# A change to a kernel

A Trainium2 kernel in raw Bass. Each change is traced through the code before it is run; then its result is given, and at the end why.

## The inputs

From the reference program:

~~~python
kernel_name = 'mk_adaln_d2_jaxref_r4_621a87'
~~~

The reference program's inputs, by name, type and shape:

~~~text
L0_attn_x: float32 [4, 1024, 256]
L0_attn_W_in: float32 [256, 1024]
L0_attn_conv_w: float32 [512, 4]
L0_attn_conv_b: float32 [512]
L0_attn_W_x: float32 [512, 33]
L0_attn_dt_w: float32 [512]
L0_attn_dt_b: float32 [512]
L0_attn_A_log: float32 [512, 16]
L0_attn_D: float32 [512]
L0_attn_W_out: float32 [512, 256]
L0_ffn_Wr: float32 [256, 8]
L0_ffn_W1: float32 [8, 256, 384]
L0_ffn_W2: float32 [8, 384, 256]
L0_ffn_W3: float32 [8, 256, 384]
L0_c: float32 [4, 256]
L0_wmod: float32 [256, 1536]
L1_attn_Wqkv: float32 [3072, 256]
L1_attn_Wo: float32 [256, 1024]
L1_ffn_gate_w: float32 [16, 256]
L1_ffn_w1: float32 [16, 256, 512]
L1_ffn_w2: float32 [16, 512, 256]
L1_c: float32 [4, 256]
L1_wmod: float32 [256, 1536]
~~~

## The kernel

This version passes the check below. Parts that the changes do not touch are left out, as marked.

~~~python
from contextlib import ExitStack
import numpy as np
import concourse.bass as bass
from concourse import mybir
ALU = mybir.AluOpType
ACT = mybir.ActivationFunctionType
F32 = mybir.dt.float32
U32, I32 = mybir.dt.uint32, mybir.dt.int32
AX_X = mybir.AxisListType.X
P = 128
B, T, E = 4, 1024, 256
TILES = B * T // P
TPB = T // P
KE = E // P
EPS_LN = 1e-5
DI, NS, DC = 512, 16, 4
MD = DI // P
CH = 512
CPB = T // CH
CT = CH // P
# ... lines 21 to 23 left out
RING_B = 2
EXPERTS0, H0 = 8, 384
# ... lines 26 to 37 stand in the diff
    pass
class Semaphores:
    def __init__(self, nc, prefix):
        self.nc, self.prefix, self.taken = nc, prefix, []
    def __enter__(self):
        return self
    def __call__(self, name):
        self.taken.append(self.nc.alloc_semaphore(self.prefix + name))
        return self.taken[-1]
    def __exit__(self, *failure):
        if not any(failure):
            self.nc.clear_and_free_semaphores(self.taken)
            self.nc.all_engine_barrier()
def link_on(eng, sem):
    count = [0]
    def link(ins):
        count[0] += 1
        ins.then_inc(sem, 1)
        eng.wait_ge(sem, count[0])
# ... lines 57 to 90 left out
def phase_mamba(nc, d, sh):
    with ExitStack() as ctx:
        sb = lambda name, shape: ctx.enter_context(nc.sbuf_tensor(name, shape, F32))
        ps = lambda name, shape: ctx.enter_context(nc.psum_tensor(name, shape, F32))
        sem = ctx.enter_context(Semaphores(nc, "ss_"))
        CHUNKS, HALVES, GH = B * CPB, MD // 2, NS // 2
        HS, GS = 2 * NS, 4
        GC = HALVES * GH
        OWN = (1, 5)
        PE_GROUPS = (0, 2, 3, 1, 4, 6, 5, 7)
        OTHER = tuple(g for g in range(GH) if g not in OWN)
        NO, NV = len(OWN), len(OTHER)
        RING_DA, RING_DBX, RING_H, RING_B, RING_C = 4, 3, 6, 2, 3
# ... lines 104 to 122 left out
        y_ps = [ps(f"y_ps{i}", [P, CH]) for i in range(2)]
# ... lines 124 to 129 left out
        mod_rows = own_h[0:6 * B].rearrange("p n m t -> p (n m t)")[:, 0:2 * E].rearrange("p (l e) -> p l e", l=2)
# ... lines 131 to 140 left out
        S = {n: sem(n) for n in names}
        b_loaded = [sem(f"b_loaded{i}") for i in range(RING_B)]
        c_loaded = [sem(f"c_loaded{i}") for i in range(RING_C)]
        x_in = [sem(f"x_in{i}") for i in range(6)]
        wmod_in, small_in, main_in, z_in = [sem("wmod_in0"), sem("wmod_in1")], sem("small_in"), sem("main_in"), sem("z_in")
        block = ctx.enter_context(nc.Block())
# ... lines 147 to 161 left out
        zeros_over = lambda tiles: sh.zeros[:].rearrange("p (o e) -> p o e", o=1).broadcast_to([P, tiles, E])
        @block.sync
        def _(sp):
# ... lines 165 to 174 left out
            def load_c(c, hf, g):
# ... lines 176 to 182 left out
                        sp.wait_ge(S["hc_ready"], hc_at(bc, bh * HS + bg * GS + GS - 1) + 1)
                if hf == 0 and g == 0:
# ... lines 185 to 194 stand in the diff
            xt = token_tiles(d["L0_attn_x"])
            w_in = d["L0_attn_W_in"].rearrange("(k p) f -> p k f", p=P)
            sp.dma_start(c_t[:], d["cT"]).then_inc(S["c_in"], 16)
            sp.dma_start(sh.x[:, 0:CT], xt[:, 0:CT]).then_inc(x_in[0], 16)
# ... lines 199 to 216 left out
            sp.dma_start(d["mod_rows"].rearrange("l j b e -> (j b) l e"), mod_rows).then_inc(S["mod_stored"], 16)
# ... lines 218 to 224 stand in the diff
                    hf, g = i // GH, i % GH
                    if i == GC - 2 and c + 1 < CHUNKS:
                        store_rows(c + 1)
                    if i + 1 < GC:
                        if c or i:
                            load_b(c, (i + 1) // GH, (i + 1) % GH)
                    elif c + 1 < CHUNKS:
# ... lines 232 to 242 stand in the diff
                pe.wait_ge(wmod_in[l], 16)
# ... lines 244 to 497 left out
                nc.scalar.copy(sh.x[:, tile:tile + 2, :], proj_ps[pair][:].rearrange("p (i e) -> p i e", i=2)).then_inc(S["out_added"], 1)
# ... lines 499 to 660 left out
                nc.vector.scalar_tensor_tensor(out=var, in0=var, scalar=1.0 / E, in1=dif, op0=ALU.mult, op1=ALU.add).then_inc(S["var_ready"], 1)
# ... lines 662 to 777 left out
def phase_route(nc, d, sh):
    NE = EXPERTS0
    RT = 4
    with ExitStack() as ctx:
        sb = lambda name, shape, dt=F32: ctx.enter_context(nc.sbuf_tensor(f"rt_{name}", shape, dt))
        ps = lambda name, shape: ctx.enter_context(nc.psum_tensor(f"rt_{name}", shape, F32))
        sem = ctx.enter_context(Semaphores(nc, "rt_"))
# ... lines 785 to 791 stand in the diff
        cand = sb("cand", [P, TILES, NE])
        rank = sb("rank", [P, TILES, NE])
        mask = sb("mask", [P, 2, TILES, NE])
        both = sb("both", [P, TILES, NE])
        iota_e = sb("iota_e", [P, TILES, NE])
        top = sb("top", [P, 2, TILES])
        idx = sb("idx", [P, TILES])
# ... lines 799 to 802 left out
        before = sb("before", [P, NE, TILES])
# ... lines 804 to 807 left out
        offs = sb("offs", [P, NE])
# ... lines 809 to 823 stand in the diff
        def _(sp):
            load_mods(sp, d, sh, 0, 1, mods_in)
            sp.dma_start(gate_w[:], d["L0_ffn_Wr"].rearrange("(k p) n -> p k n", p=P)).then_inc(gate_in, 16)
# ... lines 827 to 837 stand in the diff
            nc.gpsimd.memset(ones[:], 1.0).then_inc(pool_chain, 1)
            pool.wait_ge(pool_chain, 2)
            nc.gpsimd.affine_select(out=tri[:], in_=tri[:], compare_op=ALU.is_gt, fill=0.0, base=0, pattern=[[1, P]],
                                    channel_multiplier=-1).then_inc(consts_ready, 1)
            nc.gpsimd.iota(iota_e[:], pattern=[[0, TILES], [1, NE]], base=0, channel_multiplier=0,
                           allow_small_or_imprecise_dtypes=True).then_inc(consts_ready, 1)
            nc.gpsimd.memset(run_on[:], 1.0).then_inc(pool_chain, 1)
            pool.wait_ge(pool_chain, 3)
# ... lines 846 to 859 stand in the diff
            nc.scalar.activation(sh.var[:], sh.var[:], ACT.Sqrt).then_inc(std_ready, 1)
            with act.Fori(0, B) as b:
                for j in range(TPB):
                    act.wait_ge(row_turned, b * TPB + j + 1 + TPB)
                    act.wait_ge(logits_done, b * TPB + j + 1)
                    nc.scalar.copy(h_tr[:, j % RT], turned[j % RT][:]).then_inc(turn_copied, 1)
                act.wait_ge(logits_done, b * TPB + TPB + RT)
                nc.scalar.copy(logits[:, bass.ds(b * TPB, TPB), :], logit_ps[:]).then_inc(logits_copied, 1)
            act.wait_ge(logits_copied, B + 1)
            act.sem_inc(score_ready, 1)
            act.wait_ge(gap_ready, 1)
            nc.scalar.activation(sh.weight[:, 1], sh.weight[:, 1], ACT.Exp).then_inc(exp_ready, 1)
        @block.tensor
        def _(pe):
# ... lines 874 to 901 left out
            pe.wait_ge(masks_ready, 1)
# ... lines 903 to 908 stand in the diff
            finish_stats(nc, dve, link, sh, var_ready, std_ready)
            dve.wait_ge(mods_in, 16)
            def row_free(b, j):
                dve.wait_ge(row_turned, b * TPB + j + 1)
                if j % CT == 0:
                    dve.wait_ge(rows_copied[j // CT], b * 16 + 1)
# ... lines 915 to 933 stand in the diff
            link(nc.vector.tensor_tensor_scan(flat(before[:]), flat(run_on[:]), flat(total[:]), 0.0, ALU.mult, ALU.add))
            link(nc.vector.tensor_copy(count[:], before[:, :, TILES - 1]))
# ... lines 936 to 946 left out
            link(nc.vector.tensor_copy(sh.owner_i[:], owner[:]))
            link(nc.vector.tensor_tensor(cand[:], rank[:], offs[:].rearrange("p (o e) -> p o e", o=1).broadcast_to([P, TILES, NE]), ALU.add))
# ... lines 949 to 959 stand in the diff
        sb = lambda name, shape: ctx.enter_context(nc.sbuf_tensor(f"e0_{name}", shape, F32))
# ... lines 961 to 987 stand in the diff
                body(TILES0 - U + r, r, LOOPS - 1)
        exists = lambda j: not isinstance(j, int) or 0 <= j < TILES0
        early = lambda j, n: isinstance(j, int) and j < n
# ... lines 991 to 1015 stand in the diff
                pe.wait_ge(x_in[r], q * 16 + 16)
                if not early(j, 1):
                    pe.wait_ge(x_copied, j)
# ... lines 1019 to 1046 left out
            def body(j, r, q):
                hidden(j, r)
                if exists(j - 1):
                    turn_p(j - 1, (r - 1) % U)
                if exists(j + 1):
                    turn_x(j + 1, (r + 1) % U, q + (r + 1) // U)
                if exists(j - 2):
                    output(j - 2, (r - 2) % U)
# ... lines 1055 to 1061 left out
        def _(act):
            def copy_x(j, r):
# ... lines 1064 to 1066 left out
                nc.scalar.copy(xt[:, r % 2], x_ps[:]).then_inc(x_copied, 1)
            def silu(j, r):
                act.wait_ge(h_done, j + 1)
# ... lines 1070 to 1092 stand in the diff
                dve.wait_ge(p_turned, j + 1)
                if not early(j, 2):
                    dve.wait_ge(y_done, j - 1)
                nc.vector.tensor_copy(pt[:, r % 2], p_ps[:]).then_inc(p_copied, 1)
            def multiply(j, r):
                dve.wait_ge(silu_done, j + 1)
# ... lines 1099 to 1110 stand in the diff
    with ExitStack() as ctx:
        sb = lambda name, shape: ctx.enter_context(nc.sbuf_tensor(f"e1_{name}", shape, F32))
        ps = lambda name, shape: ctx.enter_context(nc.psum_tensor(f"e1_{name}", shape, F32))
        sem = ctx.enter_context(Semaphores(nc, "e1_"))
        w1 = sb("w1", [P, 2, KE, F1])
        w2 = sb("w2", [P, 2, MF1, E])
        xs = sb("xs", [P, 2, S1, E])
        xt = sb("xt", [P, KE, CAP1])
        hid = sb("hid", [P, MF1, CAP1])
        ys = sb("ys", [P, 2, S1, E])
        x_ps = [ps(f"x_ps{i}", [P, KE, P]) for i in range(2)]
        h_ps = [ps(f"h_ps{i}", [P, HALF]) for i in range(4)]
        y_ps = [ps(f"y_ps{i}", [P, E]) for i in range(2)]
        w1_in, w2_in, x_in, y_out = ([sem(f"{n}{i}") for i in range(2)] for n in ("w1_in", "w2_in", "x_in", "y_out"))
        mods_in = sem("mods_in")
        x_turned, x_copied, h_done, h_act, y_done, y_copied = (sem(n) for n in "x_turned x_copied h_done h_act y_done y_copied".split())
        block = ctx.enter_context(nc.Block())
# ... lines 1128 to 1136 left out
        exists = lambda e: not isinstance(e, int) or e < EXPERTS1
        early = lambda e, n: isinstance(e, int) and e < n
# ... lines 1139 to 1141 left out
            def load(e, r, q):
                if not early(e, 2):
                    sp.wait_ge(x_turned, (e - 1) * S1)
                sp.dma_start(xs[:, r], d["slots1"][bass.ds(e * CAP1, CAP1), :].rearrange("(t p) f -> p t f", p=P)).then_inc(x_in[r], 16)
                if not early(e, 2):
                    sp.wait_ge(y_done, (e - 1) * S1)
                one = bass.ds(e, 1)
                sp.dma_start(w1[:, r], d["L1_ffn_w1"][one].rearrange("o (k p) f -> p (o k) f", p=P)).then_inc(w1_in[r], 16)
                sp.dma_start(w2[:, r], d["L1_ffn_w2"][one].rearrange("o (m p) f -> p (o m) f", p=P)).then_inc(w2_in[r], 16)
            def body(e, r, q):
                sp.wait_ge(y_copied, (e + 1) * S1)
                sp.dma_start(d["outs1"][bass.ds(e * CAP1, CAP1), :].rearrange("(t p) f -> p t f", p=P), ys[:, r]).then_inc(y_out[r], 16)
                if exists(e + 2):
                    load(e + 2, r, q + 1)
# ... lines 1156 to 1192 left out
            def body(e, r, q):
                hidden(e, r, q)
                for t in range(S1):
                    if exists(e + 1):
                        turn_x(e + 1, 1 - r, q + r, t)
                    output(e, r, q, t)
# ... lines 1199 to 1202 left out
        def _(act):
            def body(e, r, q):
                for n in range(NH):
                    m, part = n // 2, n % 2
                    act.wait_ge(h_done, e * NH + n + 1)
                    if n == 0 and not early(e, 1):
                        act.wait_ge(y_done, e * S1)
                    nc.scalar.activation(hid[:, m, part * HALF:(part + 1) * HALF], h_ps[n % 4][:], ACT.Gelu).then_inc(h_act, 1)
            experts(act, body)
# ... lines 1212 to 1218 left out
            def body(e, r, q):
                for t in range(S1):
                    if exists(e + 1):
                        copy_x(e + 1, 1 - r, t)
                    dve.wait_ge(y_done, e * S1 + t + 1)
                    if t == 0 and not early(e, 2):
                        dve.wait_ge(y_out[r], q * 16)
                    nc.vector.tensor_copy(ys[:, r, t, :], y_ps[(r + t) % 2][:]).then_inc(y_copied, 1)
# ... lines 1227 to 1230 left out
    R = 4
    with ExitStack() as ctx:
        sb = lambda name, shape: ctx.enter_context(nc.sbuf_tensor(f"cb_{name}", shape, F32))
        sem = ctx.enter_context(Semaphores(nc, "cb_"))
        y = sb("y", [P, R, 2, E])
        tmp = sb("tmp", [P, 2, E])
        gathered = [sem(f"gathered{r}") for r in range(R)]
        x_ready, chain = sem("x_ready"), sem("chain")
        out_stored = sem("out_stored")
        block = ctx.enter_context(nc.Block())
        @block.gpsimd
        def _(pool):
            for i in range(TILES):
                if i >= R:
                    pool.wait_ge(x_ready, i - R + 1)
                for k in range(2):
                    nc.gpsimd.indirect_dma_start(out=y[:, i % R, k, :], out_offset=None, in_=d["outs1"],
                                                 in_offset=bass.IndirectOffsetOnAxis(ap=sh.slot_of[:, k, i:i + 1], axis=0)
                                                 ).then_inc(gathered[i % R], 16)
        @block.vector
        def _(dve):
            with dve.Fori(0, B) as b:
                for j in range(TPB):
                    tile, r, t = b * TPB + j, j % R, tmp[:, j % 2, :]
                    dve.wait_ge(gathered[r], b * (32 * TPB // R) + 32 * (j // R + 1))
                    nc.vector.tensor_scalar(t, y[:, r, 0, :], sh.weight[:, 0, bass.ds(tile, 1)], None, ALU.mult).then_inc(chain, 1)
                    dve.wait_ge(chain, tile * 3 + 1)
                    nc.vector.scalar_tensor_tensor(out=t, in0=y[:, r, 1, :], scalar=sh.weight[:, 1, bass.ds(tile, 1)], in1=t,
                                                   op0=ALU.mult, op1=ALU.add).then_inc(chain, 1)
                    dve.wait_ge(chain, tile * 3 + 2)
                    nc.vector.tensor_tensor(t, t, sh.mods[:, 2, b, :], ALU.mult).then_inc(chain, 1)
                    dve.wait_ge(chain, tile * 3 + 3)
                    nc.vector.tensor_tensor(sh.x[:, tile, :], sh.x[:, tile, :], t, ALU.add).then_inc(x_ready, 1)
        @block.sync
        def _(sp):
            out = token_tiles(d["out"])
            parts = TILES // CT
            for i in range(parts):
                sp.wait_ge(x_ready, (i + 1) * CT)
                sp.dma_start(out[:, i * CT:(i + 1) * CT], sh.x[:, i * CT:(i + 1) * CT]).then_inc(out_stored, 16)
            sp.wait_ge(out_stored, 16 * parts)
def phase_attention(nc, d, sh):
    R = 2
# ... lines 1274 to 1276 left out
    PAIRS, NE = TPB // 2, EXPERTS1
    PIECES = 3 * CPB
    with ExitStack() as ctx:
        sb = lambda name, shape: ctx.enter_context(nc.sbuf_tensor(f"at_{name}", shape, F32))
        ps = lambda name, shape: ctx.enter_context(nc.psum_tensor(f"at_{name}", shape, F32))
        sem = ctx.enter_context(Semaphores(nc, "at_"))
# ... lines 1283 to 1291 stand in the diff
        v = sb("v", [P, 2, TPB, DH])
# ... lines 1293 to 1307 left out
        chances, cand, rank, both, iota_e, scores = (sb(n, [P, TPB, NE]) for n in "chances cand rank both iota_e scores".split())
        mask = sb("mask", [P, 2, TPB, NE])
        run_on, plus, before = (sb(n, [P, NE, TPB]) for n in "run_on plus before".split())
# ... lines 1311 to 1320 stand in the diff
        block = ctx.enter_context(nc.Block())
        ADD = tuple(1 + 3 * j for j in range(TPB))
# ... lines 1323 to 1327 left out
        def batches(eng, body):
            body(0, True, False)
            with eng.Fori(1, B - 1) as b:
                body(b, False, False)
# ... lines 1332 to 1354 stand in the diff
                                    pattern=[[-1, P]], channel_multiplier=1).then_inc(S["later_set"], 1)
# ... lines 1356 to 1367 left out
            def scatter(rb):
                pool.wait_ge(S["slots_ready"], rb + 1)
                for j in range(TPB):
                    i = rb * TPB + j
                    for k in range(2):
# ... lines 1373 to 1381 stand in the diff
                    pool.sem_inc(S["rows_left"], 1)
            scatter(B - 1)
            pool.wait_ge(S["scattered"], 2 * TILES * 16)
# ... lines 1385 to 1392 left out
            pe.sem_inc(S["row_turned"], 4)
# ... lines 1394 to 1420 left out
                nc.tensor.matmul(qk_ps[:, TPB * NE:2 * TPB * NE], ones[:], both[:], start=True, stop=True).then_inc(S["ranked"], 1)
# ... lines 1422 to 1576 left out
                chance(B - 1, pair)
# ... lines 1578 to 1595 stand in the diff
                stat = lambda i: sh.stats[:, at, i]
                mean, dif, var = sh.mean[:, at], sh.dif[:, at], sh.var[:, at]
                count = [0]
                def link(ins):
                    count[0] += 1
                    ins.then_inc(S[f"stats{which}_chain"], 1)
                    dve.wait_ge(S[f"stats{which}_chain"], nb * STATS_OPS + count[0])
# ... lines 1603 to 1621 left out
                dve.wait_ge(S["r_half_ready"], tile + 1)
# ... lines 1623 to 1647 left out
                    v.tensor_tensor(both[:], mask[:, 0], mask[:, 1], ALU.add).then_inc(S["masks_ready"], 1)
# ... lines 1649 to 1671 left out
                v.tensor_copy(sh.slot_of[:, :, bass.ds(rb * TPB, TPB)], slot[:]).then_inc(S["slots_ready"], 1)
# ... lines 1673 to 1681 left out
            def normalise_rows(nb, j):
# ... lines 1683 to 1685 left out
                dve.wait_ge(S["row_turned"], tile + 1)
                nc.vector.scalar_tensor_tensor(out=rows[:, j % 4, :], in0=sh.x[:, tile, :], scalar=sh.mean[:, bass.ds(tile, 1)],
                                               in1=sh.mods[:, 1, nb, :], op0=ALU.subtract, op1=ALU.mult).then_inc(S["half_ready"], 1)
# ... lines 1689 to 1699 stand in the diff
            dve.wait_ge(S["route_in"], 32)
            dve.wait_ge(S["consts_ready"], 9)
            dve.wait_ge(S["later_set"], 2)
            def batch(b, first_batch, last_batch):
# ... lines 1704 to 1736 left out
                for n in range(N + 4):
                    if n >= 4:
# ... lines 1739 to 1745 stand in the diff
                            invert(b + 1)
# ... lines 1747 to 1769 left out
                    nc.vector.tensor_tensor(gated[:, t % 2, :], bank(t)[:, 0:E], sh.mods[:, 2, b, :], ALU.mult).then_inc(S["out_added"], 1)
                    dve.wait_ge(S["out_added"], tile + 2)
                    nc.vector.tensor_tensor(sh.x[:, tile, :], sh.x[:, tile, :], gated[:, t % 2, :], ALU.add).then_inc(S["chain"], 1)
                    dve.wait_ge(S["chain"], tile + 1)
                    nc.vector.bn_stats(sh.stats[:, tile, :], sh.x[:, tile, :]).then_inc(S["stats2_in"], 1)
# ... lines 1775 to 1784 left out
def program(nc, d):
    sh = Shared()
    with ExitStack() as ctx:
        sb = lambda name, shape, dt=F32: ctx.enter_context(nc.sbuf_tensor(name, shape, dt))
        sh.x = sb("x", [P, TILES, E])
        sh.mods = sb("mods", [P, 3, B, E])
        sh.ident = sb("ident", [P, P])
        sh.stats = sb("stats", [P, TILES, 6])
# ... lines 1793 to 1799 stand in the diff
            sh.w_in = sl("w_in", [P, KE, 2 * DI])
            sh.w_out = sl("w_out", [P, MD, E])
            sh.w_x = sl("w_x", [P, MD, 1 + 2 * NS])
            sh.w_delta = sl("w_delta", [P, MD, P])
# ... lines 1804 to 1814 stand in the diff
            phase_route(nc, d, sh)
# ... lines 1816 to 1820 left out
          "L0_ffn_Wr", "L0_ffn_W1", "L0_ffn_W2", "L0_ffn_W3", "L1_ffn_w1", "L1_ffn_w2"]
# ... lines 1822 to 1829 stand in the diff
def lay_out(inputs):
# ... lines 1831 to 1848 left out
    for n, shape in _SCRATCH.items():
# ... lines 1850 to 1859 left out
~~~

## The check

Each version is built for the chip and then run in the instruction-level simulator with its race detector on. The run must end, and the outputs must be finite and agree with the reference within bounds. A version can fail by a data race, a semaphore race, a deadlock, NaN or inf, wrong values, a read of memory that it has not written, or a refusal by the build. The simulator fills memory that was never written with NaN and refuses most reads of bytes that still belong to an earlier tile. The race detector takes semaphore waits and drains, with what follows from them, as order. Queue order serves between TensorE's matmuls and transposes, except in the row-tile case below; on another engine it does not order a compute instruction's write after an earlier compute instruction's read, whatever the distance. It also counts as data races, when nothing orders them, two engines on one PSUM bank and 32-partition quadrant, reads included; two matmuls from different row tiles of one tiling mode into one bank and quadrant; and two Pool instructions in which different Q7 cores both read or both write the same 16 partitions, the cores being counted from each operand's start partition. A wait on an engine's compute instruction covers its earlier compute instructions. Most reads of SBUF or PSUM bytes last written under another tensor's name are refused, padding included.

## Change 1, to the kernel above

~~~diff
--- before.py
+++ after.py
@@ -26,12 +26,14 @@
 MH0 = H0 // P
 SLOTS0 = 2 * B * T + EXPERTS0 * P
 TILES0 = SLOTS0 // P
+META = 4
+ROW = E + META
 HEADS, DH = 8, 128
 EXPERTS1, F1 = 16, 512
 MF1 = F1 // P
 CAP1 = int(1.25 * B * T * 2 / EXPERTS1)
 SLOTS1 = EXPERTS1 * CAP1 + P
-FILL0, FILL1 = TILES0 // (B * CPB), EXPERTS1 * CAP1 // P // (B * CPB)
+FILL1 = EXPERTS1 * CAP1 // P // (B * CPB)
 def token_tiles(ap):
     return ap.rearrange("b (j p) e -> p (b j) e", p=P)
 class Shared:
@@ -185,10 +187,13 @@
                     sp.wait_ge(S["bc_stored"], c * 16 + 16)
                 sp.dma_start(c_all[:, at % RING_C], d["bc_rows"][c, NS + 2 * g:NS + 2 * g + 2].partition_broadcast(P)).then_inc(c_loaded[at % RING_C], 16)
             def fill(c, g):
-                rows, n, tiles = (d["slots0"], g, 3) if g < FILL0 // 3 else (d["slots1"], g - FILL0 // 3, 2)
-                first_row = c * ((FILL0 if g < FILL0 // 3 else FILL1) * P) + n * tiles * P
-                part = rows[first_row:first_row + tiles * P, :].rearrange("(a p) e -> p a e", p=P)
-                sp.dma_start(part, zeros_over(tiles)).then_inc(S["filled"], 16)
+                first_row = c * (FILL1 * P) + g * 2 * P
+                part = d["slots1"][first_row:first_row + 2 * P, :].rearrange("(a p) e -> p a e", p=P)
+                sp.dma_start(part, zeros_over(2)).then_inc(S["filled"], 16)
+            def store_x(c):
+                sp.wait_ge(S["out_added"], (c + 1) * 2)
+                rows = d["sums0"][c * CH:(c + 1) * CH, :].rearrange("(j p) e -> p j e", p=P)
+                sp.dma_start(rows, sh.x[:, c * CT:(c + 1) * CT]).then_inc(sh.x_stored, 16)
             def load_w(b):
                 sp.wait_ge(S["out_done"], b * CPB * 2)
                 sp.dma_start(sh.w_out[:], d["L0_attn_W_out"].rearrange("(k p) f -> p k f", p=P)).then_inc(S["w_loaded"], 16)
@@ -218,7 +223,7 @@
             sp.wait_ge(S["mod_stored"], 16)
             sp.dma_start(sh.mods[:, 2], d["mod_rows"][0, 2].partition_broadcast(P)).then_inc(S["g_in"], 16)
             sp.wait_ge(S["zeros_set"], 1)
-            for rows in (d["slots1"][FILL1 * P * CHUNKS:], d["outs1"][EXPERTS1 * CAP1:]):
+            for rows in (d["slots1"][FILL1 * P * CHUNKS:], d["outs1"][EXPERTS1 * CAP1:], d["sums0"][B * T:]):
                 sp.dma_start(rows.rearrange("(a p) e -> p a e", p=P), zeros_over(rows.shape[0] // P)).then_inc(S["filled"], 16)
             for c in range(CHUNKS):
                 for i in range(GC):
@@ -232,11 +237,14 @@
                         load_b(c + 1, 0, 0)
                     if c or i:
                         load_c(c, hf, g)
-                    if i % 2:
+                    if i % 2 and i // 2 < FILL1 // 2:
                         fill(c, i // 2)
+                    if c and i == GC - 3:
+                        store_x(c - 1)
                     if i == 5 and c and c % CPB == 0:
                         load_w(c // CPB)
-            sp.wait_ge(S["filled"], 16 * (GH * CHUNKS + 2))
+            sp.wait_ge(S["filled"], 16 * (FILL1 // 2 * CHUNKS + 3))
+            store_x(CHUNKS - 1)
         @block.tensor
         def _(pe):
             def mod_product(l):
@@ -785,7 +793,12 @@
         gate_w = sb("gate_w", [P, KE, NE])
         half = sb("half", [P, 4, E])
         row8 = sb("row8", [P, TPB, E])
-        h_rows = sb("h_rows", [P, TILES, E])
+        meta, token, spare = sb("meta", [P, TILES, META]), sb("token", [P, TILES]), sb("spare", [P, 1])
+        lane, block_at = sb("lane", [P, P]), sb("block_at", [P, TILES0])
+        hot_lane, hot_block = sb("hot_lane", [P, 2, 2, TPB, P]), sb("hot_block", [P, 2, 2, TPB, TILES0])
+        slot_i = sb("slot_i", [P, 2, TILES], I32)
+        lane_of, block_of = sb("lane_of", [P, 2, TILES]), sb("block_of", [P, 2, TILES])
+        held, empty = sb("held", [P, TILES0]), sb("empty", [P, TILES0])
         h_tr = sb("h_tr", [P, RT, KE, P])
         logits = sb("logits", [P, TILES, NE])
         scores = sb("scores", [P, TILES, NE])
@@ -809,15 +822,17 @@
         slot = sb("slot", [P, 2, TILES])
         wsum = sb("wsum", [P, TILES])
         tiles_at = sb("tiles_at", [P, TILES0])
-        owner = sb("owner", [P, TILES0])
+        owner = sh.owner
         turned = [ps(f"turned{i}", [P, KE, P]) for i in range(RT)]
         logit_ps = ps("logit_ps", [P, TPB, NE])
         tri_ps, tot_ps = ps("tri_ps", [P, TILES, NE]), ps("tot_ps", [P, TILES, NE])
+        held_ps = ps("held_ps", [P, TILES0])
         (mods_in, gate_in, var_ready, std_ready, chain, half_ready, row_ready, row_turned, turn_copied, logits_done,
-         logits_copied, consts_ready, score_ready, masks_ready, ranked, gap_ready, exp_ready, slots_ready, scattered, pool_chain) = (
+         logits_copied, consts_ready, score_ready, masks_ready, ranked, gap_ready, exp_ready, meta_ready, meta_stored, lane_hot, block_hot, held_done,
+         pool_chain) = (
             sem(n) for n in ("mods_in gate_in var_ready std_ready chain half_ready row_ready row_turned turn_copied logits_done "
                              "logits_copied consts_ready score_ready masks_ready ranked gap_ready exp_ready "
-                             "slots_ready scattered pool_chain").split())
+                             "meta_ready meta_stored lane_hot block_hot held_done pool_chain").split())
         rows_copied = [sem(f"rows_copied{th}") for th in range(CPB)]
         block = ctx.enter_context(nc.Block())
         @block.sync
@@ -827,11 +842,18 @@
             with sp.Fori(0, B) as b:
                 for th in range(CPB):
                     sp.wait_ge(row_ready, b * TPB + (th + 1) * CT + 4)
-                    sp.dma_start(h_rows[:, bass.ds(b * TPB + th * CT, CT), :], row8[:, th * CT:(th + 1) * CT, :]).then_inc(rows_copied[th], 16)
+                    rows = d["rows0"][bass.ds(b * T + th * CH, CH), 0:E].rearrange("(j p) e -> p j e", p=P)
+                    sp.dma_start(rows, row8[:, th * CT:(th + 1) * CT, :]).then_inc(rows_copied[th], 16)
             for e in range(EXPERTS0):
                 for i, name in enumerate(("L0_ffn_W1", "L0_ffn_W3")):
                     sp.dma_start(sh.w13[:, e, i], d[name][e].rearrange("(k p) f -> p k f", p=P)).then_inc(sh.e0_w_in, 16)
                 sp.dma_start(sh.w2_0[:, e], d["L0_ffn_W2"][e].rearrange("(m p) f -> p m f", p=P)).then_inc(sh.e0_w_in, 16)
+            sp.wait_ge(meta_ready, 1)
+            with nc.allow_non_contiguous_dma(reason="four numbers a row"):
+                sp.dma_start(d["rows0"][:, E:].rearrange("(t p) c -> p t c", p=P), meta[:]).then_inc(meta_stored, 16)
+            for th in range(CPB):
+                sp.wait_ge(rows_copied[th], 16 * B + 1)
+            sp.wait_ge(meta_stored, 16)
         @block.gpsimd
         def _(pool):
             nc.gpsimd.memset(tri[:], 1.0).then_inc(pool_chain, 1)
@@ -846,14 +868,14 @@
             nc.gpsimd.memset(run_on[:, :, 0:1], 0.0).then_inc(consts_ready, 1)
             nc.gpsimd.iota(tiles_at[:], pattern=[[P, TILES0]], base=0, channel_multiplier=0,
                            allow_small_or_imprecise_dtypes=True).then_inc(consts_ready, 1)
-            pool.wait_ge(slots_ready, 1)
-            for th in range(CPB):
-                pool.wait_ge(rows_copied[th], 16 * B + 1)
-            for i in range(TILES):
-                for k in range(2):
-                    nc.gpsimd.indirect_dma_start(out=d["slots0"], out_offset=bass.IndirectOffsetOnAxis(ap=sh.slot_of[:, k, i:i + 1], axis=0),
-                                                 in_=h_rows[:, i, :], in_offset=None).then_inc(scattered, 16)
-            pool.wait_ge(scattered, 2 * TILES * 16)
+            for dst, pattern, base, step in ((token, [[P, TILES]], 1, 1), (spare, [[0, 1]], B * T + 1, 1), (lane, [[1, P]], 0, 0),
+                                             (block_at, [[1, TILES0]], 0, 0)):
+                nc.gpsimd.iota(dst[:], pattern=pattern, base=base, channel_multiplier=step,
+                               allow_small_or_imprecise_dtypes=True).then_inc(consts_ready, 1)
+            of_token = lambda b: token[:, b * TPB:(b + 1) * TPB].rearrange("p (k t o) -> p k t o", k=1, o=1).broadcast_to([P, 2, TPB, TILES0])
+            for b in range(B):
+                pool.wait_ge(block_hot, 2 * b + 1)
+                nc.gpsimd.tensor_tensor(hot_block[:, b % 2], hot_block[:, b % 2], of_token(b), ALU.mult).then_inc(block_hot, 1)
         @block.scalar
         def _(act):
             act.wait_ge(var_ready, 1)
@@ -903,6 +925,14 @@
             pe.wait_ge(consts_ready, 1)
             nc.tensor.matmul(tri_ps[:], tri[:], both[:], start=True, stop=True).then_inc(ranked, 1)
             nc.tensor.matmul(tot_ps[:], ones[:], both[:], start=True, stop=True).then_inc(ranked, 1)
+            for b in range(B):
+                pe.wait_ge(lane_hot, b + 1)
+                pe.wait_ge(block_hot, 2 * b + 2)
+                for k in range(2):
+                    for j in range(TPB):
+                        last = nc.tensor.matmul(held_ps[:], hot_lane[:, b % 2, k, j, :], hot_block[:, b % 2, k, j, :],
+                                                start=(b == 0 and k == 0 and j == 0), stop=(b == B - 1 and k == 1 and j == TPB - 1))
+                last.then_inc(held_done, 1)
         @block.vector
         def _(dve):
             link = link_on(dve, chain)
@@ -915,19 +945,26 @@
             norm_rows(nc, dve, sh, half, row8, half_ready, row_ready, row_free)
             over = lambda a: a.rearrange("p (t o) -> p t o", o=1).broadcast_to([P, TILES, NE])
             dve.wait_ge(score_ready, 1)
-            dve.wait_ge(consts_ready, 4)
+            dve.wait_ge(consts_ready, 8)
             values = logits
             for k in range(2):
                 link(nc.vector.tensor_reduce(top[:, k], values[:], AX_X, ALU.max))
                 link(nc.vector.tensor_tensor(cand[:], values[:], over(top[:, k]), ALU.is_lt))
                 link(nc.vector.scalar_tensor_tensor(out=cand[:], in0=cand[:], scalar=float(NE), in1=iota_e[:], op0=ALU.mult, op1=ALU.add))
-                link(nc.vector.tensor_reduce(idx[:], cand[:], AX_X, ALU.min))
-                link(nc.vector.tensor_tensor(mask[:, k], iota_e[:], over(idx[:]), ALU.is_equal))
+                chosen = meta[:, :, 3] if k == 0 else idx[:]
+                link(nc.vector.tensor_reduce(chosen, cand[:], AX_X, ALU.min))
+                link(nc.vector.tensor_tensor(mask[:, k], iota_e[:], over(chosen), ALU.is_equal))
                 if k == 0:
                     link(nc.vector.scalar_tensor_tensor(out=scores[:], in0=mask[:, 0], scalar=-3e38, in1=values[:], op0=ALU.mult, op1=ALU.add))
                     values = scores
             nc.vector.tensor_tensor(both[:], mask[:, 0], mask[:, 1], ALU.add).then_inc(masks_ready, 1)
             nc.vector.tensor_tensor(sh.weight[:, 1], top[:, 1], top[:, 0], ALU.subtract).then_inc(gap_ready, 1)
+            link(nc.vector.tensor_copy(meta[:, :, 0], token[:]))
+            dve.wait_ge(exp_ready, 1)
+            link(nc.vector.tensor_scalar(wsum[:], sh.weight[:, 1], 1.0, None, ALU.add))
+            link(nc.vector.reciprocal(sh.weight[:, 0], wsum[:]))
+            link(nc.vector.tensor_tensor(meta[:, :, 2], sh.weight[:, 1], sh.weight[:, 0], ALU.mult))
+            nc.vector.tensor_tensor(meta[:, :, 1], sh.weight[:, 0], meta[:, :, 2], ALU.subtract).then_inc(meta_ready, 1)
             dve.wait_ge(ranked, 2)
             link(nc.vector.tensor_copy(total[:], tot_ps[:].rearrange("p t e -> p e t")))
             flat = lambda a: a.rearrange("p e t -> p (e t)")
@@ -949,11 +986,25 @@
             for k in range(2):
                 link(nc.vector.tensor_tensor(scores[:], mask[:, k], cand[:], ALU.mult))
                 link(nc.vector.tensor_reduce(slot[:, k], scores[:], AX_X, ALU.add))
-            nc.vector.tensor_copy(sh.slot_of[:], slot[:]).then_inc(slots_ready, 1)
-            dve.wait_ge(exp_ready, 1)
-            link(nc.vector.tensor_scalar(wsum[:], sh.weight[:, 1], 1.0, None, ALU.add))
-            link(nc.vector.reciprocal(sh.weight[:, 0], wsum[:]))
-            link(nc.vector.tensor_tensor(sh.weight[:, 1], sh.weight[:, 1], sh.weight[:, 0], ALU.mult))
+            link(nc.vector.tensor_copy(slot_i[:], slot[:]))
+            link(nc.vector.tensor_scalar(slot_i[:], slot_i[:], 7, None, ALU.arith_shift_right))
+            link(nc.vector.tensor_copy(block_of[:], slot_i[:]))
+            link(nc.vector.scalar_tensor_tensor(out=lane_of[:], in0=block_of[:], scalar=float(-P), in1=slot[:], op0=ALU.mult, op1=ALU.add))
+            wide = lambda a, b, n: a[:, :, b * TPB:(b + 1) * TPB].rearrange("p k (t o) -> p k t o", o=1).broadcast_to([P, 2, TPB, n])
+            every = lambda a, n: a[:].rearrange("p (k t o) -> p k t o", k=1, t=1).broadcast_to([P, 2, TPB, n])
+            for b in range(B):
+                if b >= 2:
+                    dve.wait_ge(held_done, b - 1)
+                nc.vector.tensor_tensor(hot_block[:, b % 2], wide(block_of, b, TILES0), every(block_at, TILES0), ALU.is_equal).then_inc(block_hot, 1)
+                nc.vector.tensor_tensor(hot_lane[:, b % 2], wide(lane_of, b, P), every(lane, P), ALU.is_equal).then_inc(lane_hot, 1)
+            dve.wait_ge(held_done, B)
+            link(nc.vector.tensor_scalar(sh.gather_i[:], held_ps[:], -1.0, 0.0, ALU.add, ALU.max))
+            link(nc.vector.tensor_copy(held[:], held_ps[:]))
+            link(nc.vector.tensor_scalar(empty[:], held[:], 0.0, None, ALU.is_equal))
+            link(nc.vector.scalar_tensor_tensor(out=empty[:], in0=empty[:], scalar=spare[:, 0:1], in1=held[:], op0=ALU.mult, op1=ALU.add))
+            link(nc.vector.tensor_scalar(sh.add_i[:], empty[:], -1.0, None, ALU.add))
+            for b in range(1, B):
+                link(nc.vector.tensor_scalar(sh.later[:, b - 1], held[:], float(b * T), None, ALU.is_gt))
 def phase_experts0(nc, d, sh):
     U = 4
     with ExitStack() as ctx:
@@ -961,27 +1012,27 @@
         ps = lambda name, shape: ctx.enter_context(nc.psum_tensor(f"e0_{name}", shape, F32))
         sem = ctx.enter_context(Semaphores(nc, "e0_"))
         w13, w2 = sh.w13, sh.w2_0
-        xs = sb("xs", [P, U, E])
+        xs = sb("xs", [P, U, ROW])
         xt = sb("xt", [P, 2, KE, P])
         act_h = sb("act_h", [P, 2, H0])
         prod = sb("prod", [P, 2, H0])
         pt = sb("pt", [P, 2, MH0, P])
-        ys = sb("ys", [P, U, E])
+        ys, gate_row, weight = sb("ys", [P, U, E]), sb("gate_row", [P, U, E]), sb("weight", [P, U])
         x_ps = ps("x_ps", [P, KE, P])
         h_ps = [ps(f"h_ps{i}", [P, H0]) for i in range(2)]
         g_ps = [ps(f"g_ps{i}", [P, H0]) for i in range(2)]
         p_ps = ps("p_ps", [P, MH0, P])
         y_ps = ps("y_ps", [P, E])
-        x_in, y_out = [sem(f"x_in{i}") for i in range(U)], [sem(f"y_out{i}") for i in range(U)]
-        x_turned, x_copied, h_done, silu_done, prod_done, p_turned, p_copied, y_done, y_copied = (
-            sem(n) for n in "x_turned x_copied h_done silu_done prod_done p_turned p_copied y_done y_copied".split())
+        x_in = [sem(f"x_in{i}") for i in range(U)]
+        x_turned, x_copied, h_done, silu_done, prod_done, p_turned, p_copied, y_done, y_copied, steps_set, weight_chain, gate_chain, added = (
+            sem(n) for n in "x_turned x_copied h_done silu_done prod_done p_turned p_copied y_done y_copied steps_set weight_chain gate_chain added".split())
         block = ctx.enter_context(nc.Block())
         LOOPS = TILES0 // U
         assert TILES0 % U == 0
-        def tiles(eng, body):
-            for r in range(U):
-                body(r, r, 0)
-            with eng.Fori(1, LOOPS - 1) as q:
+        def tiles(eng, body, apart=1):
+            for j in range(apart * U):
+                body(j, j % U, j // U)
+            with eng.Fori(apart, LOOPS - 1) as q:
                 for r in range(U):
                     body(q * U + r, r, q)
             for r in range(U):
@@ -991,25 +1042,30 @@
         @block.sync
         def _(sp):
             sp.dma_start(sh.w_qkv[:], d["wqkvT"].rearrange("(k p) (h c f) -> p k h c f", p=P, h=HEADS, c=3)).then_inc(sh.att_w_in, 16)
-            def load(j, r):
-                if not early(j, U):
-                    sp.wait_ge(x_turned, j - U + 1)
-                sp.dma_start(xs[:, r], d["slots0"][bass.ds(j * P, P), :]).then_inc(x_in[r], 16)
-            def store(j, r):
-                sp.wait_ge(y_copied, j + 1)
-                sp.dma_start(d["outs0"][bass.ds(j * P, P), :], ys[:, r]).then_inc(y_out[r], 16)
-            def body(j, r, q):
-                if exists(j + 2):
-                    load(j + 2, (r + 2) % U)
-                if exists(j - 2):
-                    store(j - 2, (r - 2) % U)
-            load(0, 0)
-            load(1, 1)
-            tiles(sp, body)
-            store(TILES0 - 2, U - 2)
-            store(TILES0 - 1, U - 1)
-            for r in range(U):
-                sp.wait_ge(y_out[r], 16 * LOOPS + 1)
+        @block.gpsimd
+        def _(pool):
+            def gather(j):
+                if j >= U:
+                    pool.wait_ge(x_turned, j - U + 1)
+                    pool.wait_ge(weight_chain, 2 * (j - U + 1))
+                nc.gpsimd.indirect_dma_start(out=xs[:, j % U, :], out_offset=None, in_=d["rows0"],
+                                             in_offset=bass.IndirectOffsetOnAxis(ap=sh.gather_i[:, j:j + 1], axis=0)).then_inc(x_in[j % U], 16)
+            def add(j):
+                pool.wait_ge(y_copied, j + 1)
+                if j:
+                    pool.wait_ge(added, j * 16)
+                nc.gpsimd.indirect_dma_start(out=d["sums0"], out_offset=bass.IndirectOffsetOnAxis(ap=sh.add_i[:, j:j + 1], axis=0),
+                                             in_=ys[:, j % U, :], in_offset=None, compute_op=ALU.add).then_inc(added, 16)
+            AHEAD, BEHIND = 3, 3
+            for j in range(AHEAD):
+                gather(j)
+            pool.wait_ge(sh.x_stored, 16 * B * CPB)
+            for j in range(TILES0 + BEHIND):
+                if j + AHEAD < TILES0:
+                    gather(j + AHEAD)
+                if j >= BEHIND:
+                    add(j - BEHIND)
+            pool.wait_ge(added, TILES0 * 16)
         @block.tensor
         def _(pe):
             def turn_x(j, r, q):
@@ -1070,23 +1126,12 @@
                 if not early(j, 2):
                     act.wait_ge(prod_done, j - 1)
                 nc.scalar.activation(act_h[:, r % 2], h_ps[r % 2][:], ACT.Silu).then_inc(silu_done, 1)
-            def copy_y(j, r, q):
-                act.wait_ge(y_done, j + 1)
-                if not early(j, U):
-                    act.wait_ge(y_out[r], q * 16 + 1)
-                nc.scalar.copy(ys[:, r], y_ps[:]).then_inc(y_copied, 1)
             def body(j, r, q):
                 silu(j, r)
                 if exists(j + 1):
                     copy_x(j + 1, (r + 1) % U)
-                if exists(j - 2):
-                    copy_y(j - 2, (r - 2) % U, q - (1 if r < 2 else 0))
-            for r in range(U):
-                act.sem_inc(y_out[r], 1)
             copy_x(0, 0)
             tiles(act, body)
-            copy_y(TILES0 - 2, U - 2, LOOPS - 1)
-            copy_y(TILES0 - 1, U - 1, LOOPS - 1)
         @block.vector
         def _(dve):
             def copy_p(j, r):
@@ -1099,12 +1144,45 @@
                 if not early(j, 2):
                     dve.wait_ge(p_turned, j - 1)
                 nc.vector.tensor_tensor(prod[:, r % 2], act_h[:, r % 2], g_ps[r % 2][:], ALU.mult).then_inc(prod_done, 1)
+            def read_weight(j, r, q):
+                dve.wait_ge(x_in[r], q * 16 + 16)
+                if not early(j, U):
+                    dve.wait_ge(y_copied, j - U + 1)
+                at = weight[:, r:r + 1]
+                nc.vector.scalar_tensor_tensor(out=at, in0=xs[:, r, E + 3:E + 4], scalar=sh.owner[:, bass.ds(j, 1)], in1=xs[:, r, E + 1:E + 2],
+                                               op0=ALU.is_equal, op1=ALU.mult).then_inc(weight_chain, 1)
+                dve.wait_ge(weight_chain, j * 2 + 1)
+                nc.vector.tensor_tensor(at, at, xs[:, r, E + 2:E + 3], ALU.add).then_inc(weight_chain, 1)
+            def gate_rows(j, r):
+                for b in range(1, B):
+                    before = sh.mods[:, 2, 0, :] if b == 1 else gate_row[:, r, :]
+                    if b > 1:
+                        dve.wait_ge(gate_chain, j * (B - 1) + b - 1)
+                    nc.vector.scalar_tensor_tensor(out=gate_row[:, r, :], in0=sh.mods[:, 1, b, :], scalar=sh.later[:, b - 1, bass.ds(j, 1)], in1=before,
+                                                   op0=ALU.mult, op1=ALU.add).then_inc(gate_chain, 1)
+            def scale_y(j, r):
+                dve.wait_ge(y_done, j + 1)
+                dve.wait_ge(gate_chain, (j + 1) * (B - 1))
+                dve.wait_ge(weight_chain, (j + 1) * 2)
+                if not early(j, U):
+                    dve.wait_ge(added, (j - U + 1) * 16)
+                nc.vector.scalar_tensor_tensor(out=ys[:, r], in0=y_ps[:], scalar=weight[:, r:r + 1], in1=gate_row[:, r, :],
+                                               op0=ALU.mult, op1=ALU.mult).then_inc(y_copied, 1)
             def body(j, r, q):
                 if exists(j - 1):
                     copy_p(j - 1, (r - 1) % U)
                 multiply(j, r)
-            tiles(dve, body)
+                read_weight(j, r, q)
+                gate_rows(j, r)
+                if exists(j - 2):
+                    scale_y(j - 2, (r - 2) % U)
+            for b in range(1, B):
+                nc.vector.tensor_tensor(sh.mods[:, 1, b, :], sh.mods[:, 2, b, :], sh.mods[:, 2, b - 1, :], ALU.subtract).then_inc(steps_set, 1)
+            dve.wait_ge(steps_set, B - 1)
+            tiles(dve, body, 2)
             copy_p(TILES0 - 1, U - 1)
+            scale_y(TILES0 - 2, U - 2)
+            scale_y(TILES0 - 1, U - 1)
 def phase_experts1(nc, d, sh):
     S1 = CAP1 // P
     HALF = CAP1 // 2
@@ -1283,9 +1361,6 @@
         w_qkv = sh.w_qkv
         w_o = sb("w_o", [P, HEADS, E])
         pos = sb("pos", [P, T])
-        gate0 = sb("gate0", [P, B, E])
-        y = sb("y", [P, R, 2, E])
-        tmp = sb("tmp", [P, 2, E])
         rows = sb("rows", [P, 4, E])
         hidden_pos = sb("later", [P, P])
         h_b = sb("h_b", [P, CPB, KE, CH])
@@ -1311,10 +1386,10 @@
         so_far, offs, spare = sb("so_far", [P, NE]), sb("offs", [P, NE]), sb("spare", [P, 1])
         top, slot, valid = (sb(n, [P, 2, TPB]) for n in "top slot valid".split())
         idx, wsum = sb("idx", [P, TPB]), sb("wsum", [P, TPB])
-        gathered = [sem(f"gathered{r}") for r in range(R)]
-        names = ("route_in stats2_in stats2_chain var2_ready std2_ready rstd2_ready r_half_ready r_row_ready r_turned_done "
+        x_first = [sem(f"x_first{th}") for th in range(CPB)]
+        names = ("x_in route_in stats2_in stats2_chain var2_ready std2_ready rstd2_ready r_half_ready r_row_ready r_turned_done "
                  "r_turn_copied logits_done chances_ready pick_chain masks_ready ranked rank_taken consts_ready slots_ready scattered rows_left "
-                 "mods_in pos_in w_o_in combine_chain combined stats_in stats_chain var_ready std_ready rstd_ready half_ready row_ready row_turned "
+                 "mods_in pos_in w_o_in stats_in stats_chain var_ready std_ready rstd_ready half_ready row_ready row_turned "
                  "h_copied later_set qk_done qk_ready scored masked max_taken bias_ready exp_done inverted "
                  "normed turned0 turned1 copied0 copied1 pv_done attn_ready out_done out_added chain").split()
         S = {n: sem(n) for n in names}
@@ -1332,23 +1407,20 @@
             body(B - 1, False, True)
         @block.sync
         def _(sp):
+            for th in range(CPB):
+                at = slice(th * CT, (th + 1) * CT)
+                sp.dma_start(sh.x[:, at], d["sums0"][th * CH:(th + 1) * CH, :].rearrange("(j p) e -> p j e", p=P)).then_inc(x_first[th], 16)
             load_mods(sp, d, sh, 1, 0, S["mods_in"])
-            sp.dma_start(gate0[:], d["mod_rows"][0, 5].partition_broadcast(P)).then_inc(S["mods_in"], 16)
             sp.dma_start(mods2[:], d["mod_rows"][1, 3:5].partition_broadcast(P)).then_inc(S["route_in"], 16)
             sp.dma_start(gate_w[:], d["gate_wT"].rearrange("(k p) n -> p k n", p=P)).then_inc(S["route_in"], 16)
             sp.dma_start(pos[:], d["posT"]).then_inc(S["pos_in"], 16)
             sp.dma_start(w_o[:], d["woT"].rearrange("(h p) e -> p h e", p=P)).then_inc(S["w_o_in"], 16)
+            for b in range(1, B):
+                rows_in = d["sums0"][b * T:(b + 1) * T, :].rearrange("(j p) e -> p j e", p=P)
+                sp.dma_start(sh.x[:, b * TPB:(b + 1) * TPB], rows_in).then_inc(S["x_in"], 16)
+                sp.wait_ge(S["x_in"], b * 16)
         @block.gpsimd
         def _(pool):
-            def fetch(i):
-                if i >= R:
-                    pool.wait_ge(S["combined"], i - R + 1)
-                for k in range(2):
-                    nc.gpsimd.indirect_dma_start(out=y[:, i % R, k, :], out_offset=None, in_=d["outs0"],
-                                                 in_offset=bass.IndirectOffsetOnAxis(ap=sh.slot_of[:, k, i:i + 1], axis=0)
-                                                 ).then_inc(gathered[i % R], 16)
-            for i in range(TPB):
-                fetch(i)
             nc.gpsimd.memset(hidden_pos[:], 0.0).then_inc(S["later_set"], 1)
             pool.wait_ge(S["later_set"], 1)
             nc.gpsimd.affine_select(out=hidden_pos[:], in_=hidden_pos[:], compare_op=ALU.is_ge, fill=-3e38, base=0,
@@ -1373,9 +1445,6 @@
                         nc.gpsimd.indirect_dma_start(out=d["slots1"], out_offset=bass.IndirectOffsetOnAxis(ap=sh.slot_of[:, k, i:i + 1], axis=0),
                                                      in_=r_rows[:, j, :], in_offset=None).then_inc(S["scattered"], 16)
             for b in range(B):
-                if b + 1 < B:
-                    for j in range(TPB):
-                        fetch((b + 1) * TPB + j)
                 if b > 0:
                     scatter(b - 1)
                     pool.wait_ge(S["scattered"], b * 2 * TPB * 16)
@@ -1578,18 +1647,12 @@
         @block.vector
         def _(dve):
             STATS_OPS = 6
-            def combine(nb, j):
-                tile, r, t = nb * TPB + j, j % R, tmp[:, j % 2, :]
-                dve.wait_ge(gathered[r], nb * (32 * TPB // R) + 32 * (j // R + 1))
-                nc.vector.tensor_scalar(t, y[:, r, 0, :], sh.weight[:, 0, bass.ds(tile, 1)], None, ALU.mult).then_inc(S["combine_chain"], 1)
-                dve.wait_ge(S["combine_chain"], tile * 3 + 1)
-                nc.vector.scalar_tensor_tensor(out=t, in0=y[:, r, 1, :], scalar=sh.weight[:, 1, bass.ds(tile, 1)], in1=t,
-                                               op0=ALU.mult, op1=ALU.add).then_inc(S["combine_chain"], 1)
-                dve.wait_ge(S["combine_chain"], tile * 3 + 2)
-                nc.vector.tensor_tensor(t, t, gate0[:, nb, :], ALU.mult).then_inc(S["combine_chain"], 1)
-                dve.wait_ge(S["combine_chain"], tile * 3 + 3)
-                nc.vector.tensor_tensor(sh.x[:, tile, :], sh.x[:, tile, :], t, ALU.add).then_inc(S["combined"], 1)
-                dve.wait_ge(S["combined"], tile + 1)
+            def stats(nb, j):
+                tile = nb * TPB + j
+                if isinstance(nb, int) and nb == 0:
+                    dve.wait_ge(x_first[j // CT], 16)
+                else:
+                    dve.wait_ge(S["x_in"], nb * 16)
                 nc.vector.bn_stats(sh.stats[:, tile, :], sh.x[:, tile, :]).then_inc(S["stats_in"], 1)
             def variance(nb, which=""):
                 at = bass.ds(nb * TPB, TPB)
@@ -1689,11 +1752,11 @@
                 dve.wait_ge(S["half_ready"], tile + 1)
                 nc.vector.scalar_tensor_tensor(out=rows[:, j % 4, :], in0=rows[:, j % 4, :], scalar=sh.rstd[:, bass.ds(tile, 1)],
                                                in1=sh.mods[:, 0, nb, :], op0=ALU.mult, op1=ALU.add).then_inc(S["row_ready"], 1)
-            dve.wait_ge(S["mods_in"], 32)
             for j in range(TPB):
-                combine(0, j)
+                stats(0, j)
             variance(0)
             invert(0)
+            dve.wait_ge(S["mods_in"], 16)
             for j in range(TPB):
                 normalise_rows(0, j)
             dve.wait_ge(S["pos_in"], 16)
@@ -1739,7 +1802,7 @@
                         keep(n - 4)
                     if not last_batch:
                         if n in ADD:
-                            combine(b + 1, ADD.index(n))
+                            stats(b + 1, ADD.index(n))
                         if n == VAR:
                             variance(b + 1)
                         if n == INVERT:
@@ -1793,7 +1856,6 @@
         sh.mean, sh.var, sh.rstd, sh.dif = (sb(name, [P, TILES]) for name in ("mean", "var", "rstd", "dif"))
         sh.slot_of = sb("slot_of", [P, 2, TILES], U32)
         sh.weight = sb("weight", [P, 2, TILES])
-        sh.owner_i = sb("owner_i", [P, TILES0], I32)
         with ExitStack() as first_block:
             sl = lambda name, shape: first_block.enter_context(nc.sbuf_tensor(name, shape, F32))
             sh.zeros = sl("zeros", [P, E])
@@ -1804,11 +1866,15 @@
             sh.conv_w = sl("conv_w", [P, MD, DC])
             sh.vecs = sl("inner_vecs", [P, 4, MD])
             sh.a_neg = sl("a_neg", [P, MD, NS])
+            sh.x_stored = ctx.enter_context(Semaphores(nc, "xo_"))("stored")
             phase_mamba(nc, d, sh)
         sh.w_qkv = sb("w_qkv", [P, KE, HEADS, 3, DH])
         sh.att_w_in = ctx.enter_context(Semaphores(nc, "aw_"))("loaded")
         with ExitStack() as second_block:
-            sw = lambda name, shape: second_block.enter_context(nc.sbuf_tensor(name, shape, F32))
+            sw = lambda name, shape, dt=F32: second_block.enter_context(nc.sbuf_tensor(name, shape, dt))
+            sh.owner_i, sh.owner = sw("owner_i", [P, TILES0], I32), sw("owner", [P, TILES0])
+            sh.gather_i, sh.add_i = sw("gather_i", [P, TILES0], U32), sw("add_i", [P, TILES0], U32)
+            sh.later = sw("later", [P, B - 1, TILES0])
             sh.w13 = sw("w13", [P, EXPERTS0, 2, KE, H0])
             sh.w2_0 = sw("w2_0", [P, EXPERTS0, MH0, E])
             sh.e0_w_in = second_block.enter_context(Semaphores(nc, "ew_"))("loaded")
@@ -1822,8 +1888,8 @@
 _SCRATCH = {
     "mod_rows": [2, 6, B, E],
     "bc_rows": [B * CPB, 2 * NS, CH],
-    "slots0": [SLOTS0, E],
-    "outs0": [SLOTS0, E],
+    "rows0": [B * T, ROW],
+    "sums0": [B * T + P, E],
     "slots1": [SLOTS1, E],
     "outs1": [SLOTS1, E],
 }
~~~

### Trace

1. The hunks in order.
- Constants: `META`, `ROW` = 260. `FILL0` goes. SLOTS0 = 9216, TILES0 = 72, CAP1 = 640, FILL1 = 10.
- Mamba sync: `fill` covers `slots1` only, `store_x` writes `sums0` on `sh.x_stored`, and there is a third tail fill.
- Route buffers: `h_rows` goes; `meta`, `token`, `spare`, `lane`, `block_at`, `hot_lane`, `hot_block`, `slot_i`, `lane_of`, `block_of`, `held`, `empty` and bank `held_ps` come, with new semaphores.
- Route sync: rows and `meta` go to `rows0`.
- Route pool: the scatter goes; four iotas and a multiply on `hot_block` come.
- Route tensor: 64 matmuls into `held_ps`.
- Route vector: weights earlier, one-hots, index tables.
- Experts 0: gather and accumulate on the Pool queue, weights and gates on Vector, Scalar loses `copy_y`.
- Attention: the combine is replaced by loads of `sh.x` from `sums0`.
- Program: `x_stored`, and tables in `second_block`.

2. Mamba fills. GC = 16, so odd `i` gives `i // 2` of 0..7, of which 0..4 pass `< FILL1 // 2`. That is 5 fills of two tiles in each of 8 chunks, 40, plus 3 tails. The final wait is `16 * (5 * 8 + 3)`, which matches. `sums0[B * T:]` has 128 rows, one tile.

3. `store_x`. Chunk c has four tiles, and each Scalar copy of a pair increments `out_added`, so `(c + 1) * 2` is right. Could sync stall itself at `i == 13` of chunk c, waiting for chunk c-1? For even c, `load_w` already waits at i = 5 for `out_done` of c * 2, so that output is due well before. The body of the Scalar stream is left out. Eight stores give 128 on `x_stored`, and Pool waits `16 * B * CPB` = 128 before the first add. `sh.x` is next written in attention, after that wait and the phase's barrier.

4. Route constants. Four increments existed on `consts_ready` (tri, `iota_e`, `run_on`, `tiles_at`); four iotas make 8, and Vector waits for 8. `token` holds 1 + 128t + p, `spare` 4097 + p. All are written before use.

5. Space. `h_rows` frees 32 KiB per partition. `hot_lane` takes 16384 bytes, `hot_block` 9216, the rest below 4 KiB. PSUM tensors printed in route are 4 + 1 + 2 + 1, eight at one bank each. This fits.

6. The one-hot handshake. Vector:
`for b in range(B): if b >= 2: dve.wait_ge(held_done, b - 1)`
then `tensor_tensor(hot_block[:, b % 2], ...).then_inc(block_hot, 1)` and `tensor_tensor(hot_lane[:, b % 2], ...).then_inc(lane_hot, 1)`.
Pool: `pool.wait_ge(block_hot, 2 * b + 1)`, then the multiply in place, `.then_inc(block_hot, 1)`.
Tensor: `pe.wait_ge(lane_hot, b + 1)`, `pe.wait_ge(block_hot, 2 * b + 2)`, then 16 matmuls reading `hot_lane[:, b % 2]` and `hot_block[:, b % 2]`.
The intended count for b = 0 is Vector 1, Pool 2. Does anything stop Vector from making the second increment?

7. Trip by hand. At b = 0 Vector writes `hot_block[:, 0]`, `block_hot` = 1, then `hot_lane[:, 0]`, `lane_hot` = 1. At b = 1 the condition `b >= 2` is false, so there is no wait. Vector writes `hot_block[:, 1]` and increments `block_hot`. Pool's multiply of batch 0 began when the value was 1 and is ordered with nothing in Vector's b = 1. Two histories bring the value to 2: {Vector 0, Pool 0} and {Vector 0, Vector 1}. In the second, Tensor's waits `lane_hot >= 1` and `block_hot >= 2` both pass while Pool is still multiplying `hot_block[:, 0]`.

8. Could `lane_hot` close it? It is incremented by Vector alone and covers Vector's earlier work, not Pool's multiply of that batch. Could the slower speed of one engine close it? Vector has two instructions, 2048 and 1152 elements per partition, between its two increments, against a Pool multiply of 1152 elements. The Trainium skill's GPSIMD page puts a two-input Pool op near 2.6 cycles an element, about 2.5 µs, against roughly 3.3 µs or more on Vector. So the intended increment probably arrives first in time, but that is duration and not a wait. The engines run in parallel and are ordered only through semaphores.

9. The other trips. Pool's b = 1 wait for 3 needs all of Vector 0, Pool 0 and Vector 1, since Vector 2 waits for `held_done` 1 and Pool 1 comes after this wait. That one is unambiguous by itself. Tensor's b = 1 wait for 4: after `held_done` 1, Vector 2 may increment while Pool 1 is unfinished, so {Vector 0, Pool 0, Vector 1, Vector 2} meets it too. At b = 2 the same holds with Vector 3. Only b = 3, waiting for 8, needs every increment. The fault repeats on the first three trips.

10. Rest of route. `held_ps` sums token numbers, at most one per slot, so empty slots stay 0. `gather_i` clamps to row 0; `add_i` sends empties to rows 4096 + p, distinct within a DMA. A token enters one expert once, so indices in one accumulate are unique, as the Trainium skill's DMA page demands. `meta` is written on Vector, three of its columns through `link` and the last by the instruction that raises `meta_ready`.

11. Experts 0. Pool step j issues `gather(j + 3)`, waiting for `weight_chain` of 2j, then `add(j - 3)`, waiting for `y_copied` of j - 2. Both come from Vector's body j - 1. Vector's `scale_y(4)` in body 6 needs `added` 16, from `add(0)` at Pool step 3, which needs body 2. No cycle. Adds are serialised by `pool.wait_ge(added, j * 16)`, which meets the DMA page's warning on accumulating DMAs over the same bytes. `gate_row[:, r]` is rewritten only after `read_weight` waited for `y_copied` of j - 3. The Vector loop with `apart=2` runs j = 0..7, q = 2..16, then the last four: 72 trips.

12. Attention. `x_first[j // CT]` serves batch 0 and `x_in` of nb * 16 later ones, with sync waiting between loads, so one semaphore has no two loads in flight. `mods_in` now gets one load and is waited for at 16. These close.

13. Weighing. The one fault is `block_hot`, shared by two producers without a wait between Vector's batch 1 increment and Pool's batch 0 increment. It shows as a wait that different increments can meet; the unordered read of `hot_block[:, 0]` against Pool's write is its consequence, so a data race report is the second candidate. Everything before it closes, and the lack of order does not depend on timing. The forecast is a semaphore race at the Tensor wait `pe.wait_ge(block_hot, 2 * b + 2)` in the routing phase.

Verdict before the run: it fails with a semaphore race (chance of passing: 6 in 100).

### Result

The version failed with a semaphore race.

~~~text
SemaphoreRace: PE (I-8519) waits for semaphore $123 rt_block_hot >= 2, which can be met by DVE (I-8880) (incremented it to 2) and also by Pool (I-8323) (incremented it to 3): on hardware the wait may pass after either.
~~~

## Trying a fix

Steps 6 and 7 found this fault: PE's wait `rt_block_hot >= 2` is met by DVE's batch 1 increment or by Pool's batch 0 one, here reaching 3. Pool's product needs its own semaphore; that also mends step 9's later trips without holding Vector back.

~~~diff
--- before.py
+++ after.py
@@ -829,9 +829,9 @@
         held_ps = ps("held_ps", [P, TILES0])
         (mods_in, gate_in, var_ready, std_ready, chain, half_ready, row_ready, row_turned, turn_copied, logits_done,
-         logits_copied, consts_ready, score_ready, masks_ready, ranked, gap_ready, exp_ready, meta_ready, meta_stored, lane_hot, block_hot, held_done,
+         logits_copied, consts_ready, score_ready, masks_ready, ranked, gap_ready, exp_ready, meta_ready, meta_stored, lane_hot, block_hot, block_named, held_done,
          pool_chain) = (
             sem(n) for n in ("mods_in gate_in var_ready std_ready chain half_ready row_ready row_turned turn_copied logits_done "
                              "logits_copied consts_ready score_ready masks_ready ranked gap_ready exp_ready "
-                             "meta_ready meta_stored lane_hot block_hot held_done pool_chain").split())
+                             "meta_ready meta_stored lane_hot block_hot block_named held_done pool_chain").split())
         rows_copied = [sem(f"rows_copied{th}") for th in range(CPB)]
         block = ctx.enter_context(nc.Block())
@@ -875,6 +875,6 @@
             of_token = lambda b: token[:, b * TPB:(b + 1) * TPB].rearrange("p (k t o) -> p k t o", k=1, o=1).broadcast_to([P, 2, TPB, TILES0])
             for b in range(B):
-                pool.wait_ge(block_hot, 2 * b + 1)
-                nc.gpsimd.tensor_tensor(hot_block[:, b % 2], hot_block[:, b % 2], of_token(b), ALU.mult).then_inc(block_hot, 1)
+                pool.wait_ge(block_hot, b + 1)
+                nc.gpsimd.tensor_tensor(hot_block[:, b % 2], hot_block[:, b % 2], of_token(b), ALU.mult).then_inc(block_named, 1)
         @block.scalar
         def _(act):
@@ -928,5 +928,5 @@
             for b in range(B):
                 pe.wait_ge(lane_hot, b + 1)
-                pe.wait_ge(block_hot, 2 * b + 2)
+                pe.wait_ge(block_named, b + 1)
                 for k in range(2):
                     for j in range(TPB):
~~~

`block_hot` then counts Vector alone and `block_named` Pool alone, so `b + 1` names one batch on each. Pool's product follows Vector's one-hot, the matmuls follow the product, and `held_done` still frees the slot for Vector's batch `b + 2`. The patch adds one semaphore and no memory. The main risk is a fault in the experts or attention phases that the first report hid; those handshakes recount cleanly where printed. Chance of passing: 80 in 100.

The patched version passed the check.

The pass confirms, in the simulator and not on a chip, that the renamed count closes the reported race. The patch cures the fault: `block_named` reaches `b + 1` only once Pool's multiply of batch `b` is done. It adds no order beyond the intended handshake, and the one-slot run-ahead of Vector stays, so no overlap or part of the change is given up.

## Why change 1 failed

The rule that decides it is in the message: a wait that different increments can meet may pass after either. Before the change there was no such buffer in routing, and its scatter waited on `slots_ready`, raised once and by Vector alone.

A chip could be harmed: the architecture page of the Trainium skill says that engines run in parallel and synchronise only through semaphores, so Tensor could read `hot_block[:, 0]` before or during Pool's multiply by token numbers. No run shows wrong values from this, and none was made on a chip.

The trace in hindsight. The forecast was right, and step 7 decided it with {Vector 0, Vector 1}.

Step 8 guessed that "the intended increment probably arrives first in time"; in the run Vector's increment came before Pool's.

Step 9 is false in saying the wait for 3 "needs all of Vector 0, Pool 0 and Vector 1". Once Tensor passes early at 2, `held_done` can reach 1 and Vector 2 can increment, so {Vector 0, Vector 1, Vector 2} also makes 3.

Step 3 rested partly on the Scalar body left out. The patched version's pass bears out, for the simulator, the conclusions of steps 3, 5, 11 and 12. It has neither the shared count nor the unordered read that step 13 put second.

To carry over. When a change hands a double-buffered tile through several engines, list for each wait every set of increments that can reach its value, including a producer running one slot ahead. A semaphore may be raised by two engines, but an increment that a wait does not count can stand in for one that it counts unless it is ordered after the wait or after the increments that it counts. A wait that needs every increment of both engines is safe without a wait between them; otherwise add that order or give each engine its own semaphore.
